# A change to a kernel

A Trainium2 kernel in raw Bass. Each change is traced through the code before it is run; then its result is given, and at the end why.

## The inputs

The reference program's inputs, by name, type and shape:

~~~text
L0_attn_x: float32 [1, 2048, 128]
L0_attn_Wk: float32 [128, 128]
L0_attn_Wv: float32 [128, 128]
L0_attn_Wr: float32 [128, 128]
L0_attn_Wo: float32 [128, 128]
L0_attn_time_decay: float32 [128]
L0_attn_time_first: float32 [128]
L0_attn_mix_k: float32 [1, 1, 128]
L0_attn_mix_v: float32 [1, 1, 128]
L0_attn_mix_r: float32 [1, 1, 128]
L0_ffn_router_w: float32 [128, 8]
L0_ffn_w1: float32 [8, 128, 512]
L0_ffn_b1: float32 [8, 512]
L0_ffn_w2: float32 [8, 128, 512]
L0_ffn_b2: float32 [8, 512]
L0_ffn_w3: float32 [8, 512, 128]
L0_ffn_b3: float32 [8, 128]
~~~

## The kernel

This version passes the check below. Parts that the changes do not touch are left out, as marked.

~~~python
import concourse.bass as bass
from concourse import mybir
from contextlib import ExitStack
def rwkv_time_mix_then_routed_moe(
    nc: bass.Bass,
    x_d: bass.AP,
    wkT_d: bass.AP,
    wvT_d: bass.AP,
    wrT_d: bass.AP,
    woT_d: bass.AP,
    cols_d: bass.AP,
    router_d: bass.AP,
    wexp_d: bass.AP,
    b1_d: bass.AP,
    b2_d: bass.AP,
    b3_d: bass.AP,
    out_d: bass.AP,
):
    f32, f32r, bf16, i32 = mybir.dt.float32, mybir.dt.float32r, mybir.dt.bfloat16, mybir.dt.int32
    ALU = mybir.AluOpType
    ACT = mybir.ActivationFunctionType
    AXX = mybir.AxisListType.X
    P = 128
    T, C = x_d.shape
    E = router_d.shape[1]
    F = b1_d.shape[1]
    K = 2
    NT = T // P
    CT = 4
    CW = CT * P
    NC = T // CW
    NF = F // P
    WE = 3 * F
    PIECES = 3 * E
    RING = 6
    NS = K * T // P + E - 1
    NSP = NS + NS % 2
    KN = K * NT
    EPS = 1e-5
    NEG = -1e38
    NB3 = E * C // P
    ROUND_UP = 0.496
    TO_INTEGER = 1.5 * 2 ** 23
    QUARTERS = 4
    xn2_d = nc.dram_tensor("xn2_rows", (T, C), f32, kind="Internal").ap()
    z_d = nc.dram_tensor("expert_rows", (K * T, C), f32, kind="Internal").ap()
    bias_d = nc.dram_tensor("bias_rows", (3, 2, E * F), f32, kind="Internal").ap()
    with ExitStack() as ctx:
        def sb(name, shape, dt=f32):
            return ctx.enter_context(nc.sbuf_tensor(name, shape, dt))
        def sem(name):
            return ctx.enter_context(nc.semaphore(name))
        ident = sb("ident", [P, P])
        zeros = sb("zeros", [P, P])
        ones = sb("ones", [P, P])
# ... lines 56 to 69 left out
        router = sb("router", [C, E])
        w_raw = sb("w_raw", [P, RING, F])
        w_two = sb("w_two", [P, E * 2 * WE], f32r)
        b_raw = sb("b_raw", [P, 3, E * F // P])
        b_hi = sb("b_hi", [P, 3, E * F // P], f32r)
        b_lo = sb("b_lo", [P, 3, E * F // P], f32r)
        xs = sb("xs", [P, NT, C])
        stats = sb("stats", [P, 2 * NT, 6])
        mv = sb("mv", [P, 2 * NT, 2])
# ... lines 79 to 81 left out
        nwt = sb("nwt", [P, 2 * NT])
        rstd = sb("rstd", [P, 2 * NT])
        nmr = sb("nmr", [P, 2 * NT])
        gates = sb("gates", [P, K, NT])
        te_i = sb("te_i", [1, NSP], i32)
# ... lines 87 to 90 left out
        psum = [ctx.enter_context(nc.psum_tensor(f"bank{i}", [P, 512], f32)) for i in range(8)]
        ident_ready, consts_ready = sem("ident_ready"), sem("consts_ready")
        pool_step = sem("pool_step")
        cols_in, proj_in, router_in, bias_in = sem("cols_in"), sem("proj_in"), sem("router_in"), sem("bias_in")
        x_in = [sem(f"x_in{c}") for c in range(NC)]
        wdec_exp, mix_ready, wscaled = sem("wdec_exp"), sem("mix_ready"), sem("wscaled")
        w_in = [sem(f"w_in{i}") for i in range(RING)]
        whi_ready, wlo_ready = sem("whi_ready"), sem("wlo_ready")
        bhi_ready, blo_ready, bias_out, bias_back, bias_pad = (
            sem("bhi_ready"), sem("blo_ready"), sem("bias_out"), sem("bias_back"), sem("bias_pad"))
        stats_ready, aggr_ready, lnv_ready, rstd0_ready, newton, rstd_ready = (
            sem("stats_ready"), sem("aggr_ready"), sem("lnv_ready"),
            sem("rstd0_ready"), sem("newton"), sem("rstd_ready"))
        nmr_ready, qsum_ready = sem("nmr_ready"), sem("qsum_ready")
        xn_ready, xnT_psum, xnT_ready, xnT_pad = sem("xn_ready"), sem("xnT_psum"), sem("xnT_ready"), sem("xnT_pad")
        k_psum, v_psum, r_psum = sem("k_psum"), sem("v_psum"), sem("r_psum")
        k_ready, v_ready, absr, er_ready, softplus_ready, logsig_ready = (
            sem("k_ready"), sem("v_ready"), sem("absr"), sem("er_ready"), sem("softplus_ready"), sem("logsig_ready"))
        state_pad, m_ready, a_ready, b_ready, d_ready, dmin_ready, dmax_ready = (
            sem("state_pad"), sem("m_ready"), sem("a_ready"), sem("b_ready"), sem("d_ready"),
            sem("dmin_ready"), sem("dmax_ready"))
        ea_ready, eb_ready, e1_ready, e2_ready = sem("ea_ready"), sem("eb_ready"), sem("e1_ready"), sem("e2_ready")
        pv_ready, num_ready, den_ready, n1_ready, n2_ready, n_ready, q1_ready = (
            sem("pv_ready"), sem("num_ready"), sem("den_ready"), sem("n1_ready"), sem("n2_ready"),
            sem("n_ready"), sem("q1_ready"))
        lnq_ready, scale_log, scale_ready, rwkv_ready = (
            sem("lnq_ready"), sem("scale_log"), sem("scale_ready"), sem("rwkv_ready"))
        o_psum, x2_ready = sem("o_psum"), sem("x2_ready")
        xn2_ready, xn2_out = ([sem(f"{n}{c}") for c in range(NC)] for n in ("xn2_ready", "xn2_out"))
        xn2T_psum, xn2T_ready, logits_psum = sem("xn2T_psum"), sem("xn2T_ready"), sem("logits_psum")
        route, gate_log, exp_ready, mask_ready, rank_psum, lo_oh_ready, hi_oh_ready, hi_kn_ready, hi_p_ready, idx_psum = (
            sem("route"), sem("gate_log"), sem("exp_ready"), sem("mask_ready"), sem("rank_psum"), sem("lo_oh_ready"),
            sem("hi_oh_ready"), sem("hi_kn_ready"), sem("hi_p_ready"), sem("idx_psum"))
        gat_ready, sca_ready, pool_passed = sem("gat_ready"), sem("sca_ready"), sem("pool_passed")
        idx_ready, offs_ready = sem("idx_ready"), sem("offs_ready")
        rows_in = [sem("rows_in0"), sem("rows_in1")]
        rowsT_psum, xh_ready, xl_ready = sem("rowsT_psum"), sem("xh_ready"), sem("xl_ready")
        h1_psum, h2_psum, silu_ready, hid_ready = sem("h1_psum"), sem("h2_psum"), sem("silu_ready"), sem("hid_ready")
        hidT_psum, hh_ready, hl_ready = sem("hidT_psum"), sem("hh_ready"), sem("hl_ready")
        y_psum, y_ready = sem("y_psum"), sem("y_ready")
        y_out = [sem("y_out0"), sem("y_out1")]
        z_in = [sem(f"z_in{c}") for c in range(NC)]
        gates_ready, mixed, out_ready, out_stored = sem("gates_ready"), sem("mixed"), sem("out_ready"), sem("out_stored")
        def sp(name, shape, dt=f32):
            return phase.enter_context(nc.sbuf_tensor(name, shape, dt))
        with ExitStack() as phase:
            xn = sp("xn", [P, 2, CT, C])
            xnT = sp("xnT", [C, 1 + T])
            kk = sp("kk", [C, 2, CW])
            vv = sp("vv", [C, 2, CW])
            rr = sp("rr", [C, 2, CW])
            mst = sp("mst", [C, 1 + T])
            num = sp("num", [C, 1 + T])
            den = sp("den", [C, 1 + T])
            ea = sp("ea", [C, 2, CW])
            eb = sp("eb", [C, 2, CW])
            e1 = sp("e1", [C, 2, CW])
            e2 = sp("e2", [C, 2, CW])
            qq = sp("qq", [C, 2, CW])
            xn2 = sp("xn2", [P, 2, CT, C])
            xn2T = sp("xn2T", [C, 2, CW])
        late = ctx.enter_context(ExitStack())
        phase = late
        bias = sp("bias", [6, E * F], f32r)
        with ExitStack() as phase:
            lo_oh = sp("lo_oh", [P, KN, P], bf16)
            hi_oh = sp("hi_oh", [P, KN, NSP], bf16)
            hi_kn = sp("hi_kn", [P, KN, NSP], bf16)
            hi_p = sp("hi_p", [P, KN, NSP], bf16)
            cand = sp("cand", [P, NT, E])
            rest = sp("rest", [P, NT, E])
            desc = sp("desc", [P, E])
            keep = sp("keep", [P, E, NT])
            top = [sp(f"top{k}", [P, NT]) for k in range(K)]
            choice = sp("choice", [P, NT])
            oh = sp("oh", [P, K, NT, E])
            mask = sp("mask", [P, E, NT], bf16)
            incl = sp("incl", [P, E, NT])
            pos = sp("pos", [P, E, NT])
            counts = sp("counts", [P, E])
            ntile = sp("ntile", [P, 1 + E])
            ends = sp("ends", [P, 1 + E])
            at = sp("at", [P, K, NT, E])
            slot = sp("slot", [P, KN])
            hi_f = sp("hi_f", [P, KN])
            lo_f = sp("lo_f", [P, KN])
            te_c = sp("te_c", [1, NSP, E - 1])
            te_f = sp("te_f", [1, NSP])
            id_i = sp("id_i", [P, NSP], i32)
            pr = sp("pr", [P, NT, 1 + E])
            total = sp("total", [P, NT])
        with ExitStack() as phase:
            rows = sp("rows", [P, 2, C])
            xh = sp("xh", [C, 2, P], f32r)
            xl = sp("xl", [C, 2, P], f32r)
            silu = sp("silu", [P, 2, F])
            hid = sp("hid", [P, 2, F])
            hh = sp("hh", [P, 2, F], f32r)
            hl = sp("hl", [P, 2, F], f32r)
            yrow = sp("yrow", [P, 2, C])
            zrow = sp("zrow", [P, K, NT, C])
        block = ctx.enter_context(nc.Block())
        ps_T, ps_K, ps_V, ps_O, ps_rank, ps_L = psum[0:6]
        ps_T2 = (ps_rank, ps_T)
        ps_R = psum[6:8]
        pe_rows, pe_y = psum[0], psum[7]
        pe_h1, pe_h2, pe_hT = psum[1:3], psum[3:5], psum[5:7]
        def tiles(buf, c):
            return buf[:, c * CT:(c + 1) * CT]
        def ln_tiles(g):
            if g < 2:
                return slice(CT, NT) if g else slice(0, CT)
            return slice(NT + (g - 2) * CT, NT + (g - 1) * CT)
        def ln_count(g):
            return ln_tiles(g).stop
        def raw_piece(k):
            raw = w_raw[:, k % RING]
            return raw if k % 3 < 2 else raw.rearrange("p (b c) -> p b c", c=C)
        def split_piece(k):
            part = w_two[:, k * 2 * F:(k + 1) * 2 * F]
            if k % 3 < 2:
                return part[:, 0:F], part[:, F:]
            part = part.rearrange("p (b h c) -> p h b c", h=2, c=C)
            return part[:, 0], part[:, 1]
        @block.sync
        def _(sp):
            def load_weights(k):
                if k >= RING:
                    sp.wait_ge(wlo_ready, k - RING + 1)
                sp.dma_start(w_raw[:, k % RING], wexp_d[:, k // 3, k % 3 * F:(k % 3 + 1) * F])\
                  .then_inc(w_in[k % RING], 16)
            def load_tokens(c):
                sp.dma_start(tiles(xs, c), x_d.rearrange("(n p) c -> p n c", p=P)[:, c * CT:(c + 1) * CT])\
                  .then_inc(x_in[c], 16)
            load_tokens(0)
            sp.dma_start(cols[:], cols_d).then_inc(cols_in, 16)
            load_tokens(1)
            for i, w in enumerate((wkT_d, wvT_d, wrT_d, woT_d)):
                sp.dma_start(wT[:, i], w).then_inc(proj_in, 16)
            load_tokens(2)
            load_tokens(3)
            for k in range(RING):
                load_weights(k)
            sp.dma_start(router[:], router_d).then_inc(router_in, 16)
            sp.dma_start(b_raw[:, 0], b1_d.rearrange("e (q f) -> (e q) f", q=P // E)).then_inc(bias_in, 16)
            sp.dma_start(b_raw[:, 1], b2_d.rearrange("e (q f) -> (e q) f", q=P // E)).then_inc(bias_in, 16)
            sp.dma_start(b_raw[:, 2, 0:NB3], b3_d.rearrange("e (q h) -> (e q) h", q=P // E))\
              .then_inc(bias_in, 16)
            sp.wait_ge(bhi_ready, 1)
            sp.wait_ge(blo_ready, 1)
            for h, b in enumerate((b_hi, b_lo)):
                part = b[:].bitcast(f32)
                sp.dma_start(bias_d[0:2, h].rearrange("b (p f) -> p b f", p=P), part[:, 0:2]).then_inc(bias_out, 16)
                sp.dma_start(bias_d[2, h, 0:E * C].rearrange("(p f) -> p f", p=P), part[:, 2, 0:NB3])\
                  .then_inc(bias_out, 16)
                sp.dma_start(bias_d[2, h, E * C:].rearrange("(p f) -> p f", p=P), part[:, 2, NB3:])\
                  .then_inc(bias_out, 16)
            for c in range(NC):
                for k in range(RING + 3 * c, RING + 3 * c + 3):
                    load_weights(k)
                sp.wait_ge(xn2_ready[c], 1)
                sp.dma_start(xn2_d.rearrange("(n p) c -> p n c", p=P)[:, c * CT:(c + 1) * CT], xn2[:, c % 2])\
                  .then_inc(xn2_out[c], 16)
            sp.wait_ge(bias_out, 96)
            sp.wait_ge(o_psum, NC)
            sp.dma_start(bias[:].bitcast(f32), bias_d.rearrange("b h f -> (b h) f")).then_inc(bias_back, 16)
            for k in range(RING + 3 * NC, PIECES):
                load_weights(k)
            sp.wait_ge(y_out[0], 16 * ((NS + 1) // 2))
            sp.wait_ge(y_out[1], 16 * (NS // 2))
            for c in range(NC):
                for k in range(K):
                    sp.dma_start(zrow[:, k, c * CT:(c + 1) * CT],
                                 z_d[k * T + c * CW:k * T + (c + 1) * CW].rearrange("(n p) c -> p n c", p=P))\
                      .then_inc(z_in[c], 16)
            for c in range(NC):
                sp.wait_ge(out_ready, c + 1)
                sp.dma_start(out_d.rearrange("(n p) c -> p n c", p=P)[:, c * CT:(c + 1) * CT], tiles(xs, c))\
                  .then_inc(out_stored, 16)
            sp.wait_ge(out_stored, 16 * NC)
        @block.gpsimd
        def _(pool):
            g = nc.gpsimd
            g.memset(eps[:], EPS).then_inc(pool_step, 1)
            g.memset(ident[:], 0.0).then_inc(pool_step, 1)
            g.memset(ones[:], 1.0).then_inc(pool_step, 1)
            g.memset(zeros[:], 0.0).then_inc(pool_step, 1)
            g.memset(ones_bf[:], 1.0).then_inc(pool_step, 1)
            pool.wait_ge(pool_step, 5)
            g.affine_select(out=ident[:], in_=ident[:], compare_op=ALU.not_equal, fill=1.0, base=0,
                            pattern=[[-1, P]], channel_multiplier=1).then_inc(pool_step, 1)
            g.affine_select(out=not_before[:], in_=zeros[:], compare_op=ALU.is_gt, fill=-1.0, base=0,
                            pattern=[[1, P]], channel_multiplier=-1).then_inc(pool_step, 1)
            g.iota(iota_f[:], pattern=[[1, P]], base=0, channel_multiplier=0,
                   allow_small_or_imprecise_dtypes=True).then_inc(pool_step, 1)
            g.iota(kn_id[:], pattern=[[P, KN]], base=0, channel_multiplier=0,
                   allow_small_or_imprecise_dtypes=True).then_inc(pool_step, 1)
            g.iota(p_id[:], pattern=[[0, 1]], base=1, channel_multiplier=1,
                   allow_small_or_imprecise_dtypes=True).then_inc(pool_step, 1)
            pool.wait_ge(pool_step, 10)
            g.engine_nop().then_inc(ident_ready, 1)
            g.memset(xnT[:, 0:1], 0.0).then_inc(xnT_pad, 1)
            g.memset(mst[:, 0:1], NEG).then_inc(state_pad, 1)
            g.memset(num[:, 0:1], 0.0).then_inc(state_pad, 1)
            g.memset(den[:, 0:1], 0.0).then_inc(state_pad, 1)
            n = 10
            for i in range(3):
                g.affine_select(out=sel_tmp[:], in_=ones[0:6], compare_op=ALU.is_ge, fill=0.0, base=-2 * i,
                                pattern=[[0, P]], channel_multiplier=1).then_inc(pool_step, 1)
                n += 1
                pool.wait_ge(pool_step, n)
                g.affine_select(out=sel[i][:], in_=sel_tmp[:], compare_op=ALU.is_ge, fill=0.0, base=2 * i + 1,
# ... lines 303 to 308 left out
            def weights_lo(k):
                pool.wait_ge(whi_ready, k + 1)
                hi, lo = split_piece(k)
                g.tensor_tensor(lo, raw_piece(k), hi.bitcast(f32), ALU.subtract).then_inc(wlo_ready, 1)
            def key_exponent(c):
                b = c % 2
                pool.wait_ge(m_ready, c + 1)
                if c >= 2:
                    pool.wait_ge(den_ready, c - 1)
                g.tensor_tensor(eb[:, b], kk[:, b], mst[:, 1 + c * CW:1 + (c + 1) * CW], ALU.subtract)\
                 .then_inc(b_ready, 1)
            def decay_exponent(c):
                pool.wait_ge(m_ready, c + 1)
                if c >= 2:
                    pool.wait_ge(den_ready, c - 1)
                    pool.wait_ge(num_ready, c - 1)
                g.tensor_tensor(ea[:, c % 2], mst[:, c * CW:(c + 1) * CW], mst[:, 1 + c * CW:1 + (c + 1) * CW],
                                ALU.subtract).then_inc(a_ready, 1)
            def state_value(c):
                b = c % 2
                pool.wait_ge(eb_ready, c + 1)
                pool.wait_ge(v_ready, c + 1)
                pool.wait_ge(d_ready, c + 1)
                g.tensor_tensor(kk[:, b], eb[:, b], vv[:, b], ALU.mult).then_inc(pv_ready, 1)
            def current_share(c):
                b = c % 2
                pool.wait_ge(e2_ready, c + 1)
                g.tensor_tensor(vv[:, b], e2[:, b], vv[:, b], ALU.mult).then_inc(n2_ready, 1)
            def add_shares(c):
                b = c % 2
                pool.wait_ge(n1_ready, c + 1)
                pool.wait_ge(n2_ready, c + 1)
                g.tensor_tensor(e1[:, b], e1[:, b], vv[:, b], ALU.add).then_inc(n_ready, 1)
# ... lines 342 to 366 left out
            add_shares(3)
            for k in range(6, PIECES):
                weights_lo(k)
            for h in range(2):
# ... lines 371 to 375 left out
            def gather(j, p, waits=True):
                if waits:
                    pool.wait_ge(rowsT_psum, j - 1)
                    pool.sem_inc(pool_passed, 1)
                g.tensor_copy(gat_now[:, p:p + 1], gat_i[:, bass.ds(j, 1)]).then_inc(gat_ready, 1)
                pool.wait_ge(gat_ready, j + 1)
                pool.sem_inc(pool_passed, 1)
                g.indirect_dma_start(
                    out=rows[:, p], out_offset=None, in_=xn2_d,
                    in_offset=bass.IndirectOffsetOnAxis(ap=gat_now[:, p:p + 1], axis=0))\
                 .then_inc(rows_in[p], 16)
            def scatter(j, p):
                pool.wait_ge(y_ready, j + 1)
                pool.sem_inc(pool_passed, 1)
                g.tensor_copy(sca_now[:, p:p + 1], sca_i[:, bass.ds(j, 1)]).then_inc(sca_ready, 1)
                pool.wait_ge(sca_ready, j + 1)
                pool.sem_inc(pool_passed, 1)
                g.indirect_dma_start(
                    out=z_d, out_offset=bass.IndirectOffsetOnAxis(ap=sca_now[:, p:p + 1], axis=0),
                    in_=yrow[:, p], in_offset=None, bounds_check=K * T - 1, oob_is_err=False)\
                 .then_inc(y_out[p], 16)
            pool.wait_ge(idx_ready, 2)
            for c in range(NC):
                pool.wait_ge(xn2_out[c], 16)
            LAG = 5
            for j in range(LAG):
                gather(j, j % 2, waits=j >= 2)
            assert (NS - LAG) % 2 == 0
            with pool.Fori(0, (NS - LAG) // 2) as jj:
                for s in range(2):
                    gather(2 * jj + (LAG + s), (LAG + s) % 2)
                    scatter(2 * jj + s, s)
            for j in range(NS - LAG, NS):
                scatter(j, j % 2)
        @block.scalar
        def _(act):
            a = nc.scalar
            act.preload_act_table_set("natural_log_exp_and_others")
            act.wait_ge(cols_in, 16)
            a.activation(wdec[:], cols[:, 0:1], ACT.Exp).then_inc(wdec_exp, 1)
            def inverse_root_guess(g):
                s, n = ln_tiles(g), g + 1
                act.wait_ge(aggr_ready, ln_count(g))
                act.wait_ge(ident_ready, 1)
                a.activation(lnv[:, s], mv[:, s, 1], ACT.Ln, bias=eps[:, 0:1]).then_inc(lnv_ready, 1)
                act.wait_ge(lnv_ready, n)
                a.activation(rstd0[:, s], lnv[:, s], ACT.Exp, scale=-0.5).then_inc(rstd0_ready, 1)
            def token_rows(c):
                act.wait_ge(nmr_ready, 1 + (c > 0))
                if c >= 2:
                    act.wait_ge(xnT_psum, c - 1)
                for t in range(c * CT, (c + 1) * CT):
                    last = a.activation(xn[:, c % 2, t % CT], xs[:, t], ACT.Identity, bias=nmr[:, t:t + 1],
                                        scale=rstd[:, t:t + 1])
                last.then_inc(xn_ready, 1)
            def token_columns(c):
                act.wait_ge(xnT_psum, c + 1)
                a.activation(xnT[:, 1 + c * CW:1 + (c + 1) * CW], ps_T[:], ACT.Copy).then_inc(xnT_ready, 1)
            def keys(c):
                act.wait_ge(k_psum, c + 1)
                if c >= 2:
                    act.wait_ge(num_ready, c - 1)
                a.activation(kk[:, c % 2], ps_K[:], ACT.Copy).then_inc(k_ready, 1)
            def values(c):
                act.wait_ge(v_psum, c + 1)
                if c >= 2:
                    act.wait_ge(n_ready, c - 1)
                a.activation(vv[:, c % 2], ps_V[:], ACT.Copy).then_inc(v_ready, 1)
            def receptance_magnitude(c):
                act.wait_ge(r_psum, c + 1)
                if c >= 2:
                    act.wait_ge(scale_log, c - 1)
                a.activation(rr[:, c % 2], ps_R[c % 2][:], ACT.Abs).then_inc(absr, 1)
            def receptance_exponential(c):
                act.wait_ge(absr, c + 1)
                a.activation(rr[:, c % 2], rr[:, c % 2], ACT.Exp, scale=-1.0).then_inc(er_ready, 1)
            def receptance_logarithm(c):
                act.wait_ge(er_ready, c + 1)
                a.activation(rr[:, c % 2], rr[:, c % 2], ACT.Ln, bias=1.0).then_inc(softplus_ready, 1)
            def weights_hi(k):
                act.wait_ge(w_in[k % RING], 16 * (k // RING + 1))
                a.activation(split_piece(k)[0], raw_piece(k), ACT.Copy).then_inc(whi_ready, 1)
            def decay_exponential(c):
                act.wait_ge(a_ready, c + 1)
                act.wait_ge(mix_ready, 2)
                a.activation(ea[:, c % 2], ea[:, c % 2], ACT.Exp, bias=wdec[:, 0:1]).then_inc(ea_ready, 1)
            def key_exponential(c):
                act.wait_ge(b_ready, c + 1)
                a.activation(eb[:, c % 2], eb[:, c % 2], ACT.Exp).then_inc(eb_ready, 1)
            def past_exponential(c):
                act.wait_ge(dmax_ready, c + 1)
                a.activation(e1[:, c % 2], e1[:, c % 2], ACT.Exp, scale=-1.0).then_inc(e1_ready, 1)
            def current_exponential(c):
                act.wait_ge(dmin_ready, c + 1)
                a.activation(e2[:, c % 2], e2[:, c % 2], ACT.Exp).then_inc(e2_ready, 1)
            def denominator_logarithm(c):
                act.wait_ge(qsum_ready, c + 1)
                a.activation(qq[:, c % 2], qq[:, c % 2], ACT.Ln).then_inc(lnq_ready, 1)
            def output_scale(c):
                act.wait_ge(scale_log, c + 1)
                a.activation(qq[:, c % 2], qq[:, c % 2], ACT.Exp).then_inc(scale_ready, 1)
            def second_rows(c):
                act.wait_ge(nmr_ready, 3 + c)
                for t in range(c * CT, (c + 1) * CT):
                    last = a.activation(xn2[:, c % 2, t % CT], xs[:, t], ACT.Identity,
                                        bias=nmr[:, NT + t:NT + t + 1], scale=rstd[:, NT + t:NT + t + 1])
                last.then_inc(xn2_ready[c], 1)
            def second_columns(c):
                act.wait_ge(xn2T_psum, c + 1)
                if c >= 2:
                    act.wait_ge(logits_psum, c - 1)
                a.activation(xn2T[:, c % 2], ps_T2[c % 2][:], ACT.Copy).then_inc(xn2T_ready, 1)
            inverse_root_guess(0)
            token_rows(0)
            token_columns(0)
            inverse_root_guess(1)
            weights_hi(0)
            weights_hi(1)
            act.wait_ge(bias_in, 48)
            act.wait_ge(bias_pad, 1)
            a.activation(b_hi[:], b_raw[:], ACT.Copy).then_inc(bhi_ready, 1)
            token_rows(1)
            keys(0)
            token_rows(2)
            weights_hi(2)
            token_columns(1)
            values(0)
            key_exponential(0)
            receptance_magnitude(0)
            decay_exponential(0)
            keys(1)
            past_exponential(0)
            current_exponential(0)
            receptance_exponential(0)
            token_rows(3)
            receptance_logarithm(0)
            decay_exponential(1)
            token_columns(2)
            denominator_logarithm(0)
            key_exponential(1)
            values(1)
            receptance_magnitude(1)
            past_exponential(1)
            receptance_exponential(1)
            output_scale(0)
            receptance_logarithm(1)
            current_exponential(1)
            keys(2)
            token_columns(3)
            denominator_logarithm(1)
            values(2)
            decay_exponential(2)
            output_scale(1)
            keys(3)
            receptance_magnitude(2)
            key_exponential(2)
            current_exponential(2)
# ... lines 533 to 578 left out
            a.activation(pr[:], pr[:], ACT.Exp).then_inc(exp_ready, 1)
            weights_hi(PIECES - 1)
            for h in range(2):
                part = slice(h * KN // 2, (h + 1) * KN // 2)
# ... lines 583 to 585 left out
            def x_hi(j, p, first=False):
                act.wait_ge(rowsT_psum, j + 1)
                if not first:
                    act.wait_ge(h2_psum, j - 1)
                a.activation(xh[:, p], pe_rows[:, 0:P], ACT.Copy).then_inc(xh_ready, 1)
            def silu_of(j, p, first=False):
                act.wait_ge(h1_psum, j + 1)
                if not first:
                    act.wait_ge(hid_ready, j - 1)
                a.activation(silu[:, p], pe_h1[p][:], ACT.Silu).then_inc(silu_ready, 1)
            def hid_hi(j, p, first=False):
                act.wait_ge(hidT_psum, j + 1)
                if not first:
                    act.wait_ge(y_psum, j - 1)
                a.activation(hh[:, p], pe_hT[p][:], ACT.Copy).then_inc(hh_ready, 1)
# ... lines 601 to 621 left out
        def _(dve):
            v = nc.vector
            def statistics(g):
                s, n = ln_tiles(g), ln_count(g)
                for t in range(s.start, s.stop):
                    v.bn_stats(stats[:, t], xs[:, t % NT]).then_inc(stats_ready, 1)
            def aggregate(g):
                s, n = ln_tiles(g), ln_count(g)
                dve.wait_ge(stats_ready, n)
                for t in range(s.start, s.stop):
                    v.bn_aggr(mv[:, t], stats[:, t]).then_inc(aggr_ready, 1)
            def newton_step(g):
# ... lines 634 to 639 left out
                dve.wait_ge(newton, 2 * n)
                v.scalar_tensor_tensor(rstd[:, s], nwt[:, s], 1.5, rstd0[:, s], ALU.add, ALU.mult)\
                 .then_inc(rstd_ready, 1)
                dve.wait_ge(rstd_ready, n)
                v.scalar_tensor_tensor(nmr[:, s], mv[:, s, 0], -1.0, rstd[:, s], ALU.mult, ALU.mult)\
                 .then_inc(nmr_ready, 1)
            def prepare_decay():
                dve.wait_ge(wdec_exp, 1)
                v.tensor_scalar(wdec[:], wdec[:], -1.0, None, ALU.mult).then_inc(mix_ready, 1)
                v.memset(wdec_row[:], 0.0).then_inc(mix_ready, 1)
                dve.wait_ge(mix_ready, 2)
                v.tensor_scalar(wdec_row[:], wdec_row[:], wdec[:, 0:1], None, ALU.add).then_inc(mix_ready, 1)
            def prepare_projections():
                v.tensor_scalar(omix[:], cols[:, 2:5], -1.0, 1.0, ALU.mult, ALU.add).then_inc(mix_ready, 1)
                dve.wait_ge(mix_ready, 4)
                dve.wait_ge(proj_in, 64)
                for i in range(3):
                    v.tensor_scalar(wcur[:, i], wT[:, i], cols[:, 2 + i:3 + i], None, ALU.mult).then_inc(wscaled, 1)
                    v.tensor_scalar(wprev[:, i], wT[:, i], omix[:, i:i + 1], None, ALU.mult).then_inc(wscaled, 1)
            def span(c):
                return slice(1 + c * CW, 1 + (c + 1) * CW), slice(c * CW, (c + 1) * CW)
            def running_maximum(c):
                now, prev = span(c)
                dve.wait_ge(k_ready, c + 1)
                v.tensor_tensor_scan(mst[:, now], wdec_row[:], kk[:, c % 2], mst[:, c * CW:c * CW + 1],
                                     ALU.add, ALU.max).then_inc(m_ready, 1)
            def output_exponent(c):
                now, prev = span(c)
                dve.wait_ge(m_ready, c + 1)
                if c >= 2:
                    dve.wait_ge(o_psum, c - 1)
                v.scalar_tensor_tensor(e1[:, c % 2], kk[:, c % 2], cols[:, 1:2], mst[:, prev], ALU.add, ALU.subtract)\
                 .then_inc(d_ready, 1)
            def d_min(c):
                dve.wait_ge(d_ready, c + 1)
                if c >= 2:
                    dve.wait_ge(n2_ready, c - 1)
                v.tensor_scalar(e2[:, c % 2], e1[:, c % 2], 0.0, None, ALU.min).then_inc(dmin_ready, 1)
            def d_max(c):
                v.tensor_scalar(e1[:, c % 2], e1[:, c % 2], 0.0, None, ALU.max).then_inc(dmax_ready, 1)
            def denominator(c):
                now, prev = span(c)
                dve.wait_ge(ea_ready, c + 1)
                dve.wait_ge(eb_ready, c + 1)
                v.tensor_tensor_scan(den[:, now], ea[:, c % 2], eb[:, c % 2], den[:, c * CW:c * CW + 1],
                                     ALU.mult, ALU.add).then_inc(den_ready, 1)
            def numerator(c):
                now, prev = span(c)
                dve.wait_ge(pv_ready, c + 1)
                v.tensor_tensor_scan(num[:, now], ea[:, c % 2], kk[:, c % 2], num[:, c * CW:c * CW + 1],
                                     ALU.mult, ALU.add).then_inc(num_ready, 1)
            def past_denominator(c):
                now, prev = span(c)
                dve.wait_ge(e1_ready, c + 1)
                dve.wait_ge(den_ready, c + 1)
                v.tensor_tensor(qq[:, c % 2], e1[:, c % 2], den[:, prev], ALU.mult).then_inc(q1_ready, 1)
            def output_denominator(c):
                dve.wait_ge(q1_ready, c + 1)
                dve.wait_ge(e2_ready, c + 1)
                v.tensor_tensor(qq[:, c % 2], e2[:, c % 2], qq[:, c % 2], ALU.add).then_inc(qsum_ready, 1)
            def past_numerator(c):
                now, prev = span(c)
                dve.wait_ge(num_ready, c + 1)
                v.tensor_tensor(e1[:, c % 2], e1[:, c % 2], num[:, prev], ALU.mult).then_inc(n1_ready, 1)
            def log_sigmoid(c):
                dve.wait_ge(softplus_ready, c + 1)
                v.scalar_tensor_tensor(rr[:, c % 2], ps_R[c % 2][:], 0.0, rr[:, c % 2], ALU.min, ALU.subtract)\
                 .then_inc(logsig_ready, 1)
            def output_scale_log(c):
                dve.wait_ge(lnq_ready, c + 1)
                dve.wait_ge(logsig_ready, c + 1)
                v.tensor_tensor(qq[:, c % 2], rr[:, c % 2], qq[:, c % 2], ALU.subtract).then_inc(scale_log, 1)
            def output(c):
                dve.wait_ge(scale_ready, c + 1)
                dve.wait_ge(n_ready, c + 1)
                v.tensor_tensor(e1[:, c % 2], e1[:, c % 2], qq[:, c % 2], ALU.mult).then_inc(rwkv_ready, 1)
            def residual(c):
                dve.wait_ge(o_psum, c + 1)
                v.tensor_tensor(tiles(xs, c), ps_O[:].rearrange("p (t c) -> p t c", c=C), tiles(xs, c),
                                ALU.add).then_inc(x2_ready, 1)
            def second_statistics(c):
                dve.wait_ge(x2_ready, c + 1)
                statistics(2 + c)
            def second_rows(c):
                dve.wait_ge(nmr_ready, 3 + c)
                dve.wait_ge(xn2_out[c - 2], 16)
                dve.wait_ge(xn2T_psum, c - 1)
                for t in range(c * CT, (c + 1) * CT):
                    last = v.tensor_scalar(xn2[:, c % 2, t % CT], xs[:, t], rstd[:, NT + t:NT + t + 1],
                                           nmr[:, NT + t:NT + t + 1], ALU.mult, ALU.add)
                last.then_inc(xn2_ready[c], 1)
            dve.wait_ge(x_in[0], 16)
            statistics(0)
            aggregate(0)
            dve.wait_ge(cols_in, 16)
            prepare_decay()
            newton_step(0)
            prepare_projections()
            for c in range(1, NC):
                dve.wait_ge(x_in[c], 16)
            statistics(1)
            aggregate(1)
            newton_step(1)
            v.memset(b_raw[:, 2, NB3:], 0.0).then_inc(bias_pad, 1)
            dve.wait_ge(state_pad, 3)
            running_maximum(0)
            output_exponent(0)
            d_min(0)
            d_max(0)
            denominator(0)
            running_maximum(1)
            past_denominator(0)
            numerator(0)
            output_exponent(1)
            output_denominator(0)
            d_min(1)
            log_sigmoid(0)
            past_numerator(0)
            d_max(1)
            output_scale_log(0)
            denominator(1)
            past_denominator(1)
            numerator(1)
            output(0)
            output_denominator(1)
            running_maximum(2)
            log_sigmoid(1)
            past_numerator(1)
            output_scale_log(1)
            output_exponent(2)
            output(1)
            d_min(2)
            residual(0)
# ... lines 773 to 811 left out
            def step(ins):
                n[0] += 1
                ins.then_inc(route, 1)
                dve.wait_ge(route, n[0])
            def over_e(t):
                return t.unsqueeze(2).broadcast_to([P, NT, E])
# ... lines 818 to 821 left out
            step(v.tensor_scalar(desc[:], iota_f[:, 0:E], -1.0, float(E), ALU.mult, ALU.add))
            dve.wait_ge(logits_psum, NC)
            for k in range(K):
                score = logits if k == 0 else rest[:]
# ... lines 826 to 879 left out
            def x_lo(j, p):
                dve.wait_ge(xh_ready, j + 1)
                v.tensor_tensor(xl[:, p], pe_rows[:, 0:P], xh[:, p].bitcast(f32), ALU.subtract)\
                 .then_inc(xl_ready, 1)
            def hidden(j, p, first=False):
                dve.wait_ge(silu_ready, j + 1)
                dve.wait_ge(h2_psum, j + 1)
                if not first:
                    dve.wait_ge(hidT_psum, j - 1)
                v.tensor_tensor(hid[:, p], silu[:, p], pe_h2[p][:], ALU.mult).then_inc(hid_ready, 1)
            def hid_lo(j, p):
                dve.wait_ge(hh_ready, j + 1)
                v.tensor_tensor(hl[:, p], pe_hT[p][:], hh[:, p].bitcast(f32), ALU.subtract).then_inc(hl_ready, 1)
            def y_copy(j, p, scattered=None):
                dve.wait_ge(y_psum, j + 1)
                if scattered is not None:
                    dve.wait_ge(y_out[p], scattered)
                v.tensor_reduce(yrow[:, p], pe_y[:, 0:2 * C].rearrange("p (h c) -> p c h", h=2), AXX, ALU.add)\
                 .then_inc(y_ready, 1)
# ... lines 899 to 905 left out
            hidden(2, 0)
            hid_lo(1, 1)
            y_copy(0, 0)
            x_lo(4, 0)
            hidden(3, 1)
            hid_lo(2, 0)
            y_copy(1, 1)
            with dve.Fori(0, (NS - 7) // 2) as jj:
                for s in range(2):
                    x_lo(2 * jj + (5 + s), (5 + s) % 2)
                    hidden(2 * jj + (4 + s), s)
                    hid_lo(2 * jj + (3 + s), (3 + s) % 2)
                    y_copy(2 * jj + (2 + s), s, scattered=16 * jj + 16)
            for j in range(NS - 3, NS + 2):
                if j + 1 < NS:
                    x_lo(j + 1, (j + 1) % 2)
                if j < NS:
                    hidden(j, j % 2)
                if j - 1 < NS:
                    hid_lo(j - 1, (j - 1) % 2)
                y_copy(j - 2, j % 2, scattered=16 * ((j - 2) // 2))
            dve.wait_ge(gates_ready, 1)
            for c in range(NC):
                dve.wait_ge(z_in[c], 16 * K)
                for k in range(K):
                    for t in range(c * CT, (c + 1) * CT):
                        last = v.scalar_tensor_tensor(xs[:, t], zrow[:, k, t], gates[:, k, t:t + 1], xs[:, t],
                                                      ALU.mult, ALU.add)
                        last.then_inc(mixed, 1)
                    if k == 0:
                        dve.wait_ge(mixed, 2 * CT * c + CT)
                dve.wait_ge(mixed, 2 * CT * (c + 1))
                v.sem_inc(out_ready, 1)
        @block.tensor
        def _(pe):
            m = nc.tensor
            pe.wait_ge(ident_ready, 1)
            for _ in range(16):
                m.matmul(ps_O[:, 0:P], ident[:], ident[:], start=True, stop=True)
            def rows_to_channels(c):
                pe.wait_ge(xn_ready, c + 1)
                if c:
                    pe.wait_ge(xnT_ready, c)
                for t in range(CT):
                    last = m.transpose(ps_T[:, t * P:(t + 1) * P], xn[:, c % 2, t], ident[:])
                last.then_inc(xnT_psum, 1)
            def project(c, w):
                bank, done, free, n = ((ps_K, k_psum, k_ready, c), (ps_V, v_psum, v_ready, c),
                                       (ps_R[c % 2], r_psum, logsig_ready, c - 1))[w]
                pe.wait_ge(xnT_ready, c + 1)
                if n >= 1:
                    pe.wait_ge(free, n)
                m.matmul(bank[:], wcur[:, w], xnT[:, 1 + c * CW:1 + (c + 1) * CW], start=True, stop=False)
                m.matmul(bank[:], wprev[:, w], xnT[:, c * CW:(c + 1) * CW], start=False, stop=True).then_inc(done, 1)
            KEYS, VALUES, RECEPTANCES = range(3)
            def project_output(c):
                pe.wait_ge(rwkv_ready, c + 1)
                if c:
                    pe.wait_ge(x2_ready, c)
                for t in range(CT):
                    last = m.matmul(ps_O[:, t * C:(t + 1) * C], e1[:, c % 2, t * P:(t + 1) * P], wT[:, 3],
                                    start=True, stop=True)
                last.then_inc(o_psum, 1)
            def second_to_channels(c):
                pe.wait_ge(xn2_ready[c], 1)
                if c >= 2:
                    pe.wait_ge(xn2T_ready, c - 1)
                for t in range(CT):
                    last = m.transpose(ps_T2[c % 2][:, t * P:(t + 1) * P], xn2[:, c % 2, t], ident[:])
                last.then_inc(xn2T_psum, 1)
            def router_logits(c):
                pe.wait_ge(xn2T_ready, c + 1)
                for t in range(CT):
                    n = (c * CT + t) * E
                    last = m.matmul(ps_L[:, n:n + E], xn2T[:, c % 2, t * P:(t + 1) * P], router[:], start=True, stop=True)
                last.then_inc(logits_psum, 1)
            rows_to_channels(0)
            pe.wait_ge(wscaled, 6)
            pe.wait_ge(xnT_pad, 1)
            project(0, KEYS)
            project(0, VALUES)
            rows_to_channels(1)
            project(0, RECEPTANCES)
            project(1, KEYS)
            project(1, VALUES)
            rows_to_channels(2)
            project(1, RECEPTANCES)
            project(2, KEYS)
            rows_to_channels(3)
            project(2, VALUES)
            project_output(0)
            project(3, KEYS)
            project(2, RECEPTANCES)
            project(3, VALUES)
            project_output(1)
            project(3, RECEPTANCES)
            project_output(2)
            pe.wait_ge(router_in, 16)
            second_to_channels(0)
            project_output(3)
            router_logits(0)
            second_to_channels(1)
            router_logits(1)
            second_to_channels(2)
            second_to_channels(3)
            router_logits(2)
            router_logits(3)
            pe.wait_ge(mask_ready, 1)
            m.matmul(ps_K[:, 0:E * NT], ones_bf[:], mask[:].rearrange("p e n -> p (e n)"), start=True, stop=True)
            m.matmul(ps_rank[:, 0:E * NT], not_before[:], mask[:].rearrange("p e n -> p (e n)"), start=True, stop=True)\
             .then_inc(rank_psum, 1)
            for kn in range(KN):
                if kn % (KN // QUARTERS) == 0:
# ... lines 1019 to 1021 left out
                for rows_id in (hi_kn, hi_p):
                    last = m.matmul(ps_L[:, 256:256 + NSP], lo_oh[:, kn], rows_id[:, kn],
                                    start=kn == 0 and rows_id is hi_kn, stop=kn == KN - 1 and rows_id is hi_p)
            last.then_inc(idx_psum, 1)
            def expert_of(j):
                _, (e,) = nc.values_load_multi_w_load_instructions(
                    te_i[0:1, bass.ds(j, 1)], engines=[mybir.EngineType.PE], min_val=0, max_val=E - 1,
                    skip_runtime_bounds_check_because="it is a count over E - 1 comparisons")
                return e
            def rows_T(j, p, landed, first=False):
                pe.wait_ge(rows_in[p], landed)
                if not first:
                    pe.wait_ge(xl_ready, j)
                m.transpose(pe_rows[:, 0:P], rows[:, p], ident[:]).then_inc(rowsT_psum, 1)
            def up(j, p, first=False):
                e = expert_of(j)
                pe.wait_ge(xl_ready, j + 1)
                for h, (bank, done, free) in enumerate(((pe_h1, h1_psum, silu_ready), (pe_h2, h2_psum, hid_ready))):
                    if not first:
                        pe.wait_ge(free, j - 1)
                    hi, lo = (w_two[:, bass.ds(e * (2 * WE) + (2 * h + i) * F, F)] for i in range(2))
                    m.matmul(bank[p][:], xh[:, p], hi, start=True, stop=False)
                    m.matmul(bank[p][:], sel[h][:], bias[:, bass.ds(e * F, F)], start=False, stop=False)
                    m.matmul(bank[p][:], xh[:, p], lo, start=False, stop=False)
                    m.matmul(bank[p][:], xl[:, p], hi, start=False, stop=True)\
                     .then_inc(done, 1)
            def hid_T(j, p, first=False):
                pe.wait_ge(hid_ready, j + 1)
                if not first:
                    pe.wait_ge(hl_ready, j - 1)
                for f in range(NF):
                    last = m.transpose(pe_hT[p][:, f * P:(f + 1) * P], hid[:, p, f * P:(f + 1) * P], ident[:])
                last.then_inc(hidT_psum, 1)
            def down(j, p, first=False):
                e = expert_of(j)
                pe.wait_ge(hl_ready, j + 1)
                if not first:
                    pe.wait_ge(y_ready, j)
                for f in range(NF):
                    part = slice(f * P, (f + 1) * P)
                    at = e * (2 * WE) + (4 * F + 2 * f * C)
                    m.matmul(pe_y[:, 0:2 * C], hh[:, p, part], w_two[:, bass.ds(at, 2 * C)], start=f == 0, stop=False)
                    m.matmul(pe_y[:, 0:C], hl[:, p, part], w_two[:, bass.ds(at, C)], start=False, stop=False)
                last = m.matmul(pe_y[:, 0:C], sel[2][:], bias[:, bass.ds(e * C, C)], start=False, stop=True)
                last.then_inc(y_psum, 1)
            pe.wait_ge(offs_ready, 1)
            pe.wait_ge(whi_ready, PIECES)
            pe.wait_ge(wlo_ready, PIECES)
            pe.wait_ge(bias_back, 16)
            rows_T(0, 0, 16, first=True)
# ... lines 1072 to 1096 left out
def kernel(**inputs):
# ... lines 1098 to 1101 left out
    B, T, C = a["L0_attn_x"].shape
    E, H, F = a["L0_ffn_w1"].shape
    P = 128
# ... lines 1105 to 1121 left out
    for name, v in laid.items():
        v = np.ascontiguousarray(v)
        arrays[f"in_{name}"] = v
        args.append(nc.dram_tensor(f"in_{name}", v.shape, mybir.dt.from_np(v.dtype), kind="ExternalInput").ap())
    args.append(nc.dram_tensor("out_0", (T, C), mybir.dt.float32, kind="ExternalOutput").ap())
# ... lines 1127 to 1130 left out
~~~

## The check

Each version is built for the chip and then run in the instruction-level simulator with its race detector on. The run must end, and the outputs must be finite and agree with the reference within bounds. A version can fail by a data race, a semaphore race, a deadlock, NaN or inf, wrong values, a read of memory that it has not written, or a refusal by the build. The simulator fills memory that was never written with NaN and refuses most reads of bytes that still belong to an earlier tile.

## Change 1, to the kernel above

~~~diff
--- before.py
+++ after.py
@@ -134,7 +134,7 @@
         def sp(name, shape, dt=f32):
             return phase.enter_context(nc.sbuf_tensor(name, shape, dt))
         with ExitStack() as phase:
-            xn = sp("xn", [P, 2, CT, C])
+            xn = sp("xn", [P, NC, CT, C])
             xnT = sp("xnT", [C, 1 + T])
             kk = sp("kk", [C, 2, CW])
             vv = sp("vv", [C, 2, CW])
@@ -147,7 +147,6 @@
             e1 = sp("e1", [C, 2, CW])
             e2 = sp("e2", [C, 2, CW])
             qq = sp("qq", [C, 2, CW])
-            xn2 = sp("xn2", [P, 2, CT, C])
             xn2T = sp("xn2T", [C, 2, CW])
         late = ctx.enter_context(ExitStack())
         phase = late
@@ -245,17 +244,12 @@
                   .then_inc(bias_out, 16)
                 sp.dma_start(bias_d[2, h, E * C:].rearrange("(p f) -> p f", p=P), part[:, 2, NB3:])\
                   .then_inc(bias_out, 16)
+            for k in range(RING, PIECES):
+                load_weights(k)
+            sp.wait_ge(bias_out, 96)
             for c in range(NC):
-                for k in range(RING + 3 * c, RING + 3 * c + 3):
-                    load_weights(k)
-                sp.wait_ge(xn2_ready[c], 1)
-                sp.dma_start(xn2_d.rearrange("(n p) c -> p n c", p=P)[:, c * CT:(c + 1) * CT], xn2[:, c % 2])\
-                  .then_inc(xn2_out[c], 16)
-            sp.wait_ge(bias_out, 96)
-            sp.wait_ge(o_psum, NC)
+                sp.wait_ge(xn2_out[c], 16)
             sp.dma_start(bias[:].bitcast(f32), bias_d.rearrange("b h f -> (b h) f")).then_inc(bias_back, 16)
-            for k in range(RING + 3 * NC, PIECES):
-                load_weights(k)
             sp.wait_ge(y_out[0], 16 * ((NS + 1) // 2))
             sp.wait_ge(y_out[1], 16 * (NS // 2))
             for c in range(NC):
@@ -422,10 +416,8 @@
                 a.activation(rstd0[:, s], lnv[:, s], ACT.Exp, scale=-0.5).then_inc(rstd0_ready, 1)
             def token_rows(c):
                 act.wait_ge(nmr_ready, 1 + (c > 0))
-                if c >= 2:
-                    act.wait_ge(xnT_psum, c - 1)
                 for t in range(c * CT, (c + 1) * CT):
-                    last = a.activation(xn[:, c % 2, t % CT], xs[:, t], ACT.Identity, bias=nmr[:, t:t + 1],
+                    last = a.activation(xn[:, c, t % CT], xs[:, t], ACT.Identity, bias=nmr[:, t:t + 1],
                                         scale=rstd[:, t:t + 1])
                 last.then_inc(xn_ready, 1)
             def token_columns(c):
@@ -477,7 +469,7 @@
             def second_rows(c):
                 act.wait_ge(nmr_ready, 3 + c)
                 for t in range(c * CT, (c + 1) * CT):
-                    last = a.activation(xn2[:, c % 2, t % CT], xs[:, t], ACT.Identity,
+                    last = a.activation(xn[:, c, t % CT], xs[:, t], ACT.Identity,
                                         bias=nmr[:, NT + t:NT + t + 1], scale=rstd[:, NT + t:NT + t + 1])
                 last.then_inc(xn2_ready[c], 1)
             def second_columns(c):
@@ -485,6 +477,9 @@
                 if c >= 2:
                     act.wait_ge(logits_psum, c - 1)
                 a.activation(xn2T[:, c % 2], ps_T2[c % 2][:], ACT.Copy).then_inc(xn2T_ready, 1)
+                act.wait_ge(xn2_ready[c], 1)
+                act.dma_start(xn2_d.rearrange("(n p) c -> p n c", p=P)[:, c * CT:(c + 1) * CT], xn[:, c])\
+                   .then_inc(xn2_out[c], 16)
             inverse_root_guess(0)
             token_rows(0)
             token_columns(0)
@@ -722,10 +717,9 @@
                 statistics(2 + c)
             def second_rows(c):
                 dve.wait_ge(nmr_ready, 3 + c)
-                dve.wait_ge(xn2_out[c - 2], 16)
-                dve.wait_ge(xn2T_psum, c - 1)
+                dve.wait_ge(xnT_psum, NC)
                 for t in range(c * CT, (c + 1) * CT):
-                    last = v.tensor_scalar(xn2[:, c % 2, t % CT], xs[:, t], rstd[:, NT + t:NT + t + 1],
+                    last = v.tensor_scalar(xn[:, c, t % CT], xs[:, t], rstd[:, NT + t:NT + t + 1],
                                            nmr[:, NT + t:NT + t + 1], ALU.mult, ALU.add)
                 last.then_inc(xn2_ready[c], 1)
             dve.wait_ge(x_in[0], 16)
@@ -947,7 +941,7 @@
                 if c:
                     pe.wait_ge(xnT_ready, c)
                 for t in range(CT):
-                    last = m.transpose(ps_T[:, t * P:(t + 1) * P], xn[:, c % 2, t], ident[:])
+                    last = m.transpose(ps_T[:, t * P:(t + 1) * P], xn[:, c, t], ident[:])
                 last.then_inc(xnT_psum, 1)
             def project(c, w):
                 bank, done, free, n = ((ps_K, k_psum, k_ready, c), (ps_V, v_psum, v_ready, c),
@@ -971,7 +965,7 @@
                 if c >= 2:
                     pe.wait_ge(xn2T_ready, c - 1)
                 for t in range(CT):
-                    last = m.transpose(ps_T2[c % 2][:, t * P:(t + 1) * P], xn2[:, c % 2, t], ident[:])
+                    last = m.transpose(ps_T2[c % 2][:, t * P:(t + 1) * P], xn[:, c, t], ident[:])
                 last.then_inc(xn2T_psum, 1)
             def router_logits(c):
                 pe.wait_ge(xn2T_ready, c + 1)
~~~

### Trace

1. The diff in order.
   - Allocation: `xn` grows from 2 to NC chunk slots, and `xn2` goes.
   - SP: all remaining weight loads come first, then `bias_out`, then all `xn2_out[c]`, then the load of `bias`. The `xn2_d` stores, the `xn2_ready` waits and the `o_psum` wait leave SP.
   - ACT `token_rows`: the `xnT_psum` wait goes and the slot becomes c. `second_rows` writes `xn[:, c]`.
   - ACT `second_columns`: gains a wait on `xn2_ready[c]` and the store, with `xn2_out[c]`.
   - DVE `second_rows`: its two waits become `xnT_psum >= NC`, and it writes `xn[:, c]`.
   - PE: both transpose functions read `xn[:, c]`.

2. Sizes. `ps_T` holds CW = 512 columns, C = P = 128, and F = 512 fills a bank. The four x chunks loaded give NC = 4, T = 2048, NT = 16. The old loops reach piece 17 and then `range(18, PIECES)`. With `P // E` and `w_two` at E * 12288 bytes per partition, E = 8 fits: PIECES = 24, NS = 39, NSP = 40, KN = 32.

3. Early layout, in bytes from the phase base, ignoring alignment padding.
   - Now: xn 0–8192, xnT –16388, kk –20484, vv –24580, rr –28676, mst –36872, num –45068, den –53264, ea –57360, eb –61456, e1 –65552, e2 –69648, qq –73744, xn2T –77840.
   - Before: xn ended at 4096, xnT through qq sat 4096 lower, and xn2 filled 69648–73744.
   - The total is unchanged at 77840, so no space is added. The aliases of the later buffers do move.

4. `bias` is [6, 4096] fp32, 16384 bytes from the base. It used to cover xn, xnT and nearly all of kk; now it covers xn and xnT up to its last element. Can the DMA into `bias` meet a live reader? SP waits for `xn2_out[c] >= 16` for c = 0..3. Each store is issued by ACT after `xn2T_psum >= c + 1`. For c = 3 that means the transposes of all four chunks are complete, and the full 16 says the stores finished reading xn. The readers of xnT are the `project` matmuls. The last is `project(3, RECEPTANCES)`, ahead of `second_to_channels(0)` on PE. The Trainium skill's tensor engine page states that matmuls start and complete in program order, so `xn2T_psum >= 4` covers them. Writers of xnT are covered too: `project` waits for `xnT_ready` and PE waits for `xnT_pad`. The dropped `o_psum` wait protected kk, which `bias` no longer touches; e1 lies far above it.

5. Reuse of xn by the second normalisation. Slot 0: `token_rows(0)` writes, `rows_to_channels(0)` reads, `second_rows(0)` overwrites. On ACT, `token_columns(0)` waited for `xnT_psum >= 1`, and `token_columns(3)`, printed before the left-out calls, waits for 4. An ACT `second_rows` after that is behind every first transpose. On DVE, for c = 2 and 3, the new `dve.wait_ge(xnT_psum, NC)` gives the same. It also orders DVE behind ACT's `token_rows` write, because PE waited for `xn_ready >= c + 1` before transposing. Which engine takes which chunk is in left-out lines; the old index `xn2_out[c - 2]` implies c >= 2 on DVE.

6. `token_rows(2)` without its wait: it formerly reused slot 0 and now writes slot 2, which nobody has touched. `token_rows(3)` writes slot 3. The removed wait has nothing left to guard. Likewise the old `xn2_out[c - 2]` and `xn2T_psum` waits on DVE guarded a two-slot ring that no longer exists.

7. The new store on ACT. Does it read finished rows? ACT's own in-order queue would not prove that for a DMA, but `act.wait_ge(xn2_ready[c], 1)` stands between. The increment is on the last of four same-engine instructions writing that chunk; ScalarE and VectorE are strict FIFO. Source [128, 4, 128] and destination match the former pair; fp32 to fp32, no cast. The DMA page of the Trainium skill allows a plain copy issued from ACT as HWDGE. After the store, nobody writes `xn[:, c]` until `bias` or later tenants.

8. Semaphores. `xn2_out[c]` receives one 16 from one DMA; waiters are SP and Pool, both at 16. `xn2_ready[c]` has one increment, waited for by PE and ACT. `bias_out` is 2 × 3 × 16 = 96, matching. On `xn2_out[c]` no shared in-flight increments appear.

9. Could SP now jam? `load_weights(6)` needs `wlo_ready >= 1`, k = 15 needs 10, k = 23 needs 18. Pool's `weights_lo(17)` needs `whi_ready >= 18`, and ACT's `weights_hi(17)` needs `w_in[5] >= 48`, from load 17, which needs wlo 12. Each step points to smaller k. ACT's `weights_hi(23)` comes after the `pr` exponential; that needs routing, which needs logits, which need no bias load. No ACT or Pool work before this waits on `bias_back`; PE alone does, after the index matmuls. SP no longer waits on `xn2_ready` among the loads, so the loads depend on less than before. Pool waits for `xn2_out` after its weights; ACT issues those without waiting for Pool's gather. In `second_columns(3)`, `logits_psum >= 2` comes from `router_logits(1)`, which precedes `second_to_channels(2)` on PE. No cycle.

10. Routing buffers start at 16384: lo_oh –24576, the hi buffers –32256, cand –32768, rest –33280, desc –33312, the rest to about 39912. They now sit over the last element of xnT, over kk, vv, rr, mst and the start of num. The printed early write is `desc`, before the `logits_psum` wait. It falls on mst, near column 1151, chunk 2, where it formerly fell on num. Who reads mst there? Pool's `key_exponent(2)` and `decay_exponent(2)`, and DVE. DVE's `denominator(2)` waits for `ea_ready >= 3` and `eb_ready >= 3`, which ACT raises after `a_ready` and `b_ready`; `denominator(3)` does this for chunk 3, up to column 2048. The calls for chunks 2 and 3 lie in left-out DVE lines, yet the state chain needs them, and DVE's residual work feeds on them. Pool reads of mst are thus finished.

11. kk and vv under lo_oh: Pool's last vv read is `add_shares(3)`, which raises `n_ready`, and DVE's `output(3)` waits for it. kk's last reader is DVE's `numerator(3)`. rr's ACT writes precede `log_sigmoid(3)`. Routing results depend on logits of every chunk, downstream of all four outputs. Its left-out writes are not guessed at beyond that.

12. Expert phase: rows 16384–17408 through yrow –36864, zrow –53248, now over num and den only. Gathers wait for `idx_ready` and all `xn2_out`; zrow waits for all `y_out`. The old occupants are long finished. Values do not change: the same rows reach `xn2_d`, the transposes and the router.

13. Weighing. No fault emerges from the printed lines. The riskiest new access is the DMA into `bias` over xn and xnT. It is closed by `sp.wait_ge(xn2_out[c], 16)` together with ACT's `act.wait_ge(xn2T_psum, c + 1)` ahead of each store. What remains uncertain is the left-out order of ACT and DVE calls around the moved aliases. The forecast is a pass.

Verdict before the run: it passes the check (chance of passing: 88 in 100).

### Result

The version passed the check.

## Why change 1 passed

A near version failed with a data race:

~~~text
RaceCondition: Single-core race (core 0)
WRITE(bias) without proper synchronization with prior op READ(xn) which is PE instruction #89, but this WRITE is only synchronized with PE instructions through #84. The current op is SDMA packets on HWDGE queue of SP (qSPDynamicHW) engines 0,1,2,3,4,5 (#40 on engine 0).
Prior Instruction I-1420 :  PE Matmult wait:S[xn2T_ready]>=1 out=[dt.float32@bank4_set:[[512, 128], [1, 128]]] in=[dt.float32@ident_set:[[128, 128], [1, 128]], dt.float32@xn_set+1024:[[2048, 128], [1, 128]]] start_tensor_calc=True stop_tensor_calc=True is_transpose=True tile_size=(128, 128) tile_position=(0, 0) 
[cut]
~~~

From that version to this one:

~~~diff
--- before.py
+++ after.py
@@ -245,11 +245,10 @@
                 sp.dma_start(bias_d[2, h, E * C:].rearrange("(p f) -> p f", p=P), part[:, 2, NB3:])\
                   .then_inc(bias_out, 16)
-            for k in range(RING, PIECES - 3):
+            for k in range(RING, PIECES):
                 load_weights(k)
             sp.wait_ge(bias_out, 96)
-            sp.wait_ge(o_psum, NC)
+            for c in range(NC):
+                sp.wait_ge(xn2_out[c], 16)
             sp.dma_start(bias[:].bitcast(f32), bias_d.rearrange("b h f -> (b h) f")).then_inc(bias_back, 16)
-            for k in range(PIECES - 3, PIECES):
-                load_weights(k)
             sp.wait_ge(y_out[0], 16 * ((NS + 1) // 2))
             sp.wait_ge(y_out[1], 16 * (NS // 2))
~~~

The tightest spot is the DMA into `bias`. It fills 16384 bytes from the phase base, and the enlarged `xn` occupies the first 8192. `xn` now holds the second-normalisation rows too, so it is read until `second_to_channels(3)` and the store of chunk 3.

In the near version the wait meant to guard this write was `sp.wait_ge(o_psum, NC)`; SP's other waits before it were those of the weight loads and the bias stores. The fourth `o_psum` increment comes from `project_output(3)`, which PE issues before `second_to_channels(1)`, `(2)` and `(3)`. The message shows the uncovered read: a transpose of `xn_set+1024`, which is slot 2, waiting `S[xn2T_ready]>=1`, the wait `c - 1` of `second_to_channels(2)`. It is PE instruction #89; the write was ordered only through #84. Counting the printed PE calls from 1, #76 ends `project_output(3)`, #84 ends `second_to_channels(1)` and #89 opens `second_to_channels(2)`. The order past #76 must come from SP's other waits, most likely the `wlo_ready` waits of the weight loads, and it still stops short of the read.

Here SP waits `sp.wait_ge(xn2_out[c], 16)` for every c. ACT issues each store after `act.wait_ge(xn2T_psum, c + 1)`, so the wait covers both the transposes and the stores' own reads of `xn`. `project(3, RECEPTANCES)`, the last reader of `xnT`, stands earlier on PE, and the tensor engine page has matmuls complete in program order.

In the original kernel `xn2` was a separate buffer at 69648–73744, out of reach of `bias`, so `o_psum` was enough. The deciding rule comes from the code and the message: a write over reused bytes must be ordered after their last reader, here by SP's waits.

On a chip. No chip run of this version is shown, and a pass in the simulator leaves that open.

The trace in hindsight. The forecast was right. Step 4 decided it: it found the last readers of `xn` and `xnT` and the wait that covers both. One claim is false, in step 12: "now over num and den only". By step 3's own layout `mst` ends at 36872, while `zrow` starts at 36864, so `zrow` also covers the last two fp32 columns of `mst`. That does no harm, since `zrow` is loaded only after all `y_out`. Steps 5, 10 and 11 rested partly on left-out ACT, DVE and Pool calls; the pass settles, for the simulator only, that the moved aliases raise no race there.

To carry over. When a buffer takes over a second role and a later buffer aliases it, check that the wait before the aliasing write covers the last read of the new role, on every engine and DMA, rather than the old role's last read.
